# A change to a kernel

A Trainium2 kernel in raw Bass. Each change is traced through the code before it is run; then its result is given, and at the end why.

## The inputs

From the reference program:

~~~python
kernel_name = 'mk_flamingo_gated_d1_seqx_r8_e96fe5'
~~~

The reference program's inputs, by name, type and shape:

~~~text
x: float32 [16, 64, 512]
ctx_1024: float32 [16, 64, 128]
g_xattn: float32 [1]
g_ffn: float32 [1]
L0_xattn_Wq: float32 [64, 64]
L0_xattn_Wk: float32 [64, 64]
L0_xattn_Wv: float32 [64, 64]
L0_xattn_Wskip: float32 [64, 64]
L0_ffn_c1_w: float32 [16, 512]
L0_ffn_c2_w: float32 [1792, 16]
L0_ffn_w1: float32 [1792, 512]
L0_ffn_w2t: float32 [1792, 512]
~~~

## The kernel

This version passes the check below. Parts that the changes do not touch are left out, as marked.

~~~python
import concourse.bass as bass
from concourse import mybir
from contextlib import ExitStack
def flamingo_gated_layer(
    nc: bass.Bass,
    x: bass.AP,
    ctx: bass.AP,
    g_xattn: bass.AP,
    g_ffn: bass.AP,
    Wq: bass.AP,
    Wk: bass.AP,
    Wv: bass.AP,
    Wskip: bass.AP,
    c1_w: bass.AP,
    c2_w: bass.AP,
    w1: bass.AP,
    w2t: bass.AP,
    out: bass.AP,
):
# ... lines 20 to 25 left out
    P = 128
    B, C, N = x.shape
    M = ctx.shape[2]
    R = c1_w.shape[0]
    F = w1.shape[0]
    BLK = 32
    TILES = B * C // P
    PAIR = P // C
    ND = N // P
    NF = F // P
    GF = 4
    GROUPS = [(g, min(GF, NF - g)) for g in range(0, NF, GF)]
    NG = len(GROUPS)
# ... lines 39 to 44 stand in the diff
    w1_rows = w1.rearrange("(k p) n -> p k n", p=P)
    w2_rows = w2t.rearrange("(k p) n -> p k n", p=P)
    c2_rows = c2_w.rearrange("(k p) r -> p k r", p=P)
    stack = ExitStack()
    with stack:
        def sb(name, shape, dt=f32):
            return stack.enter_context(nc.sbuf_tensor(name, shape, dt))
        def bank(name):
            return stack.enter_context(nc.psum_tensor(name, [P, 512], f32))
        def sem(name):
            return stack.enter_context(nc.semaphore(name))
        w1T_hi = sb("w1T_hi", [P, ND, F], f32r)
        w1T_lo = sb("w1T_lo", [P, ND, F], f32r)
# ... lines 58 to 65 stand in the diff
        WT_lo = sb("WT_lo", [P, 2, P], f32r)
        ident = sb("ident", [P, P])
# ... lines 68 to 92 stand in the diff
        probs = sb("probs", [P, ND, PAIR, M])
        PT_hi = sb("PT_hi", [P, PAIR, N], f32r)
        PT_lo = sb("PT_lo", [P, PAIR, N], f32r)
        stats2 = sb("stats2", [P, 6])
        mv2 = sb("mv2", [P, 2])
        rstd2 = sb("rstd2", [P, 1])
        xf = sb("xf", [P, N])
        xfT_hi = sb("xfT_hi", [P, ND, P], f32r)
        xfT_lo = sb("xfT_lo", [P, ND, P], f32r)
        t_parts = sb("t_parts", [P, P], f32r)
        blk_max = sb("blk_max", [P, GW // BLK])
        is_max = sb("is_max", [P, GW], bf16)
        first = sb("first", [P, 2, GW], bf16)
        h = sb("h", [P, 2, GW])
# ... lines 107 to 113 stand in the diff
        ffn_ps = bank("ffn")
        att_ps = [bank("att0"), bank("att1")]
        s_x = [sem("x0_in"), sem("xrest_in")]
# ... lines 117 to 124 stand in the diff
        consts_ready = sem("consts_ready")
        tanh_ready = sem("tanh_ready")
        wprod_ready = sem("wprod_ready")
        whi_ready = sem("whi_ready")
        wlo_ready = sem("wlo_ready")
# ... lines 130 to 137 stand in the diff
        c2_top_ready = sem("c2_top_ready")
        c2_parts_ready = sem("c2_parts_ready")
# ... lines 140 to 147 stand in the diff
        up_lo_ready = sem("up_lo_ready")
        ctx_hi_ready = sem("ctx_hi_ready")
        ctx_lo_ready = sem("ctx_lo_ready")
        AV_done = sem("AV_done")
        AV_hi_ready = sem("AV_hi_ready")
        AV_lo_ready = sem("AV_lo_ready")
# ... lines 154 to 161 left out
        xattn_done = sem("xattn_done")
# ... lines 163 to 165 left out
        var1_ready = sem("var1_ready")
# ... lines 167 to 173 left out
        t_hi_ready = sem("t_hi_ready")
        t_ready = sem("t_ready")
# ... lines 176 to 182 left out
        hT_hi_ready = sem("hT_hi_ready")
        hT_lo_ready = sem("hT_lo_ready")
        ffn_done = sem("ffn_done")
        out_ready = sem("out_ready")
# ... lines 187 to 194 stand in the diff
            return buf[:, bass.ds(t, 1), :].rearrange("p o w -> p (o w)")
        def three_passes(ps, lhs_hi, lhs_lo, rhs_hi, rhs_lo, start=True, stop=True):
            nc.tensor.matmul(ps, lhs_hi, rhs_hi, start=start, stop=False)
            nc.tensor.matmul(ps, lhs_hi, rhs_lo, start=False, stop=False)
            return nc.tensor.matmul(ps, lhs_lo, rhs_hi, start=False, stop=stop)
        block = stack.enter_context(nc.Block())
# ... lines 201 to 229 stand in the diff
            sp.wait_ge(s_out, 16 * TILES)
        @block.gpsimd
        def _(pool):
            nc.gpsimd.memset(W_bd[:], 0.0).then_inc(zeroed, 1)
# ... lines 234 to 250 stand in the diff
                pool.wait_ge(var2_ready, t + 1)
                nc.gpsimd.tensor_tensor(rstd2[:], rstd2[:], minus_half[:], ALU.pow).then_inc(rstd2_ready, 1)
            def up_low(t):
                pool.wait_ge(up_hi_ready, t + 1)
                nc.gpsimd.tensor_tensor(up_lo[:], up[:], up_hi[:].bitcast(f32), ALU.subtract).then_inc(up_lo_ready, 1)
            def normalise(t):
                for half in range(2):
                    pool.wait_ge(inv_sum_ready, t * 2 + half + 1)
                    js = slice(half * ND // 2, (half + 1) * ND // 2)
                    cols = slice(half * ND * PAIR // 2, (half + 1) * ND * PAIR // 2)
# ... lines 261 to 280 stand in the diff
                rstd2_step(t)
        @block.scalar
        def _(act):
            act.dma_start(c2_raw[:], c2_rows).then_inc(s_c, 16)
            for r in range(REP):
# ... lines 286 to 306 stand in the diff
                    for jj in range(ND // 2):
                        for b in range(PAIR):
                            j = half * ND // 2 + jj
                            col = j * PAIR + b
                            at = (jj * PAIR + b) * M
                            last = nc.scalar.activation(probs[:, j, b, :], att_ps[half][:, at:at + M], ACT.Exp,
                                                        bias=neg_max[:, col:col + 1],
                                                        accum_out=row_sum[:, col:col + 1])
                    last.then_inc(exp_ready, 1)
            def PT_high(t):
                for b in range(PAIR):
                    act.wait_ge(probs_turned, t * 2 + b + 1)
                    nc.scalar.activation(PT_hi[:, b, :], att_ps[b][:], ACT.Copy).then_inc(PT_hi_ready, 1)
            def xfT_high(t):
                act.wait_ge(xf_turned, t + 1)
# ... lines 322 to 366 stand in the diff
        @block.vector
        def _(dve):
# ... lines 369 to 396 stand in the diff
                    w = ND * PAIR // 2
                    nc.vector.tensor_reduce(neg_max[:, half * w:(half + 1) * w],
                                            att_ps[half][:].rearrange("p (k m) -> p k m", m=M), AX.X, ALU.max,
                                            negate=True).then_inc(neg_max_ready, 1)
            def inv_sums(t):
                for half in range(2):
                    w = ND * PAIR // 2
                    dve.wait_ge(exp_ready, t * 2 + half + 1)
                    nc.vector.reciprocal(inv_sum[:, half * w:(half + 1) * w], row_sum[:, half * w:(half + 1) * w]
                                         ).then_inc(inv_sum_ready, 1)
            def PT_low(t):
                for b in range(PAIR):
                    dve.wait_ge(PT_hi_ready, t * 2 + b + 1)
                    nc.vector.tensor_tensor(PT_lo[:, b, :], att_ps[b][:], PT_hi[:, b, :].bitcast(f32), ALU.subtract
                                            ).then_inc(PT_lo_ready, 1)
            def x2_step(t):
# ... lines 413 to 422 stand in the diff
                dve.wait_ge(rstd2_ready, t + 1)
                nc.vector.tensor_scalar(xf[:], at_tile(rows, t), mv2[:, 0:1], rstd2[:], ALU.subtract, ALU.mult).then_inc(xf_ready, 1)
            def xfT_low(t):
# ... lines 426 to 436 stand in the diff
                blocks = inter_ps[g % 2][:, 0:w].rearrange("p (b i) -> p b i", i=BLK)
                nc.vector.tensor_reduce(blk_max[:, 0:w // BLK], blocks, AX.X, ALU.max).then_inc(blk_max_ready, 1)
                dve.wait_ge(blk_max_ready, n + 1)
# ... lines 440 to 445 stand in the diff
            def mask(t, g):
                w = GROUPS[g][1] * P
                n = t * NG + g
                dve.wait_ge(H_done, n + 1)
                dve.wait_ge(first_ready, n + 1)
                nc.vector.scalar_tensor_tensor(h[:, g % 2, 0:w], first[:, g % 2, 0:w], 1.0, H_ps[g % 2][:, 0:w],
                                               ALU.is_equal, ALU.mult).then_inc(h_ready, 1)
            def hT_low(t, g):
                w = GROUPS[g][1] * P
                dve.wait_ge(hT_hi_ready, t * NG + g + 1)
                nc.vector.scalar_tensor_tensor(hT_lo[:, g % 2, 0:w], turn_ps[:, 0:w], 0.0, hT_hi[:, g % 2, 0:w].bitcast(f32),
                                               ALU.max, ALU.subtract).then_inc(hT_lo_ready, 1)
            def result(t):
# ... lines 459 to 524 stand in the diff
            choose(t, 0)
            choose(t, 1)
            for g in range(NG):
                mask(t, g)
                hT_low(t, g)
                if g + 2 < NG:
                    choose(t, g + 2)
            result(t)
        @block.tensor
        def _(pe):
# ... lines 535 to 553 stand in the diff
                for b in range(PAIR):
                    for j in range(ND):
                        last = nc.tensor.transpose(att_ps[b][:, j * P:(j + 1) * P], probs[:, j, b, :], ident[:])
                    last.then_inc(probs_turned, 1)
            def xattn(t):
                pe.wait_ge(PT_lo_ready, t * 2 + 1)
# ... lines 560 to 566 stand in the diff
                pe.wait_ge(xf_ready, t + 1)
                for d in range(ND):
                    last = nc.tensor.transpose(H_ps[0][:, d * P:(d + 1) * P], xf[:, d * P:(d + 1) * P], ident[:])
                last.then_inc(xf_turned, 1)
# ... lines 571 to 579 stand in the diff
                if g == 0:
                    pe.wait_ge(t_ready, t + 1)
                if g >= 2:
                    pe.wait_ge(is_max_ready, t * NG + g - 1)
                nc.tensor.matmul(inter_ps[g % 2][:, 0:n * P], t_parts[:], c2T[:, k0 * P:(k0 + n) * P],
                                 start=True, stop=True).then_inc(inter_done, 1)
            def H(t, g):
                k0, n = GROUPS[g]
                fs = slice(k0 * P, (k0 + n) * P)
                if g >= 2:
                    pe.wait_ge(h_ready, t * NG + g - 1)
                for d in range(ND):
                    last = three_passes(H_ps[g % 2][:, 0:n * P], xfT_hi[:, d, :], xfT_lo[:, d, :], w1T_hi[:, d, fs], w1T_lo[:, d, fs],
                                        d == 0, d == ND - 1)
                last.then_inc(H_done, 1)
            def turn_h(t, g):
                pe.wait_ge(h_ready, t * NG + g + 1)
                if g >= 1:
                    pe.wait_ge(hT_lo_ready, t * NG + g)
                for k in range(GROUPS[g][1]):
                    ks = slice(k * P, (k + 1) * P)
                    last = nc.tensor.transpose(turn_ps[:, ks], h[:, g % 2, ks], ident[:])
                last.then_inc(h_turned, 1)
# ... lines 603 to 631 stand in the diff
                for k in range(n):
                    last = nc.tensor.transpose(inter_ps[g % 2][:, k * P:(k + 1) * P],
# ... lines 634 to 678 stand in the diff
            inter(t, 0)
            inter(t, 1)
            H(t, 0)
            H(t, 1)
            for g in range(NG):
                turn_h(t, g)
                if g + 2 < NG:
                    inter(t, g + 2)
                    H(t, g + 2)
                down(t, g)
_INS = ['x', 'ctx_1024', 'g_xattn', 'g_ffn', 'L0_xattn_Wq', 'L0_xattn_Wk', 'L0_xattn_Wv', 'L0_xattn_Wskip',
# ... lines 690 to 705 left out
~~~

## The check

Each version is built for the chip and then run in the instruction-level simulator with its race detector on. The run must end, and the outputs must be finite and agree with the reference within bounds. A version can fail by a data race, a semaphore race, a deadlock, NaN or inf, wrong values, a read of memory that it has not written, or a refusal by the build. The simulator fills memory that was never written with NaN and refuses most reads of bytes that still belong to an earlier tile.

## Change 1, to the kernel above

~~~diff
--- before.py
+++ after.py
@@ -39,6 +39,8 @@
     GW = GF * P
     EPS = 1e-5
     REP = P // R
+    W1_SLOTS = TILES - 1
+    W2_SLOTS = 4
     x_rows = x.rearrange("(t b) c n -> (b c) t n", b=PAIR)
     out_rows = out.rearrange("(t b) c n -> (b c) t n", b=PAIR)
     ctx_rows = ctx.rearrange("(t b) c m -> (b c) t m", b=PAIR)
@@ -58,8 +60,7 @@
         w2_hi = sb("w2_hi", [P, NF, N], f32r)
         w2_lo = sb("w2_lo", [P, NF, N], f32r)
         c2T = sb("c2T", [P, F], f32r)
-        c1T_hi = sb("c1T_hi", [P, ND * P], f32r)
-        c1T_lo = sb("c1T_lo", [P, ND * P], f32r)
+        c1T_parts = sb("c1T_parts", [P, ND, 2, P // 2], f32r)
         G_hi = sb("G_hi", [P, P], f32r)
         G_lo = sb("G_lo", [P, P], f32r)
         WT_hi = sb("WT_hi", [P, 2, P], f32r)
@@ -68,25 +69,31 @@
         doubling = sb("doubling", [P, GW], bf16)
         minus_half = sb("minus_half", [P, 1])
         eps = sb("eps", [P, 1])
+        over_n = sb("over_n", [P, 1])
+        minus_over_n = sb("minus_over_n", [P, 1])
         gates = sb("gates", [P, 2])
         tanh_g = sb("tanh_g", [P, 2])
+        W_in = sb("W_in", [P, 4, C])
         W_bd = sb("W_bd", [P, 4, P])
         c2_raw = sb("c2_raw", [P, NF, R])
-        c2_top = sb("c2_top", [P, NF, R], f32r)
-        c2_parts = sb("c2_parts", [P, NF + 1, 4, R])
-        w2_stage = sb("w2_stage", [P, 2, N])
+        w2_stage = sb("w2_stage", [P, W2_SLOTS, N])
         rows = sb("rows", [P, TILES, N])
-        stats1 = sb("stats1", [P, 6])
-        mv1 = sb("mv1", [P, 2])
+        x_sum = sb("x_sum", [P, 1])
+        neg_mean = sb("neg_mean", [P, 1])
+        square_sum = sb("square_sum", [P, 1])
+        var_eps = sb("var_eps", [P, 1])
         rstd1 = sb("rstd1", [P, 1])
+        centred = sb("centred", [P, N])
         up = sb("up", [P, N])
         up_hi = sb("up_hi", [P, N], f32r)
         up_lo = sb("up_lo", [P, N], f32r)
         ctx_all = sb("ctx_all", [P, TILES, M])
-        ctx_hi = sb("ctx_hi", [P, PAIR * M], f32r)
-        ctx_lo = sb("ctx_lo", [P, PAIR * M], f32r)
-        AV_hi = sb("AV_hi", [P, 4, P], f32r)
-        AV_lo = sb("AV_lo", [P, 4, P], f32r)
+        ctx_hi = sb("ctx_hi", [P, M], f32r)
+        ctx_lo = sb("ctx_lo", [P, M], f32r)
+        A_hi = sb("A_hi", [P, PAIR * M], f32r)
+        A_lo = sb("A_lo", [P, PAIR * M], f32r)
+        v_hi = sb("v_hi", [P, 2 * PAIR, C], f32r)
+        v_lo = sb("v_lo", [P, 2 * PAIR, C], f32r)
         neg_max = sb("neg_max", [P, ND * PAIR])
         row_sum = sb("row_sum", [P, ND * PAIR])
         inv_sum = sb("inv_sum", [P, ND * PAIR])
@@ -107,7 +114,7 @@
         hT_hi = sb("hT_hi", [P, 2, GW], f32r)
         hT_lo = sb("hT_lo", [P, 2, GW], f32r)
         c1_rep = xf
-        w1_stage = h
+        c2_parts = h[:].rearrange("p a b -> p (a b)")[:, 0:(NF + 1) * 4 * R].rearrange("p (k a r) -> p k a r", a=4, r=R)
         inter_ps = [bank("inter0"), bank("inter1")]
         H_ps = [bank("H0"), bank("H1")]
         turn_ps = bank("turn")
@@ -117,8 +124,8 @@
         s_small = sem("small_in")
         s_c = sem("c_in")
         s_ctx = sem("ctx_in")
-        s_w1 = [sem("w1_even_in"), sem("w1_odd_in")]
-        s_w2 = [sem("w2_even_in"), sem("w2_odd_in")]
+        s_w1 = [sem(f"w1_slot{n}_in") for n in range(W1_SLOTS)]
+        s_w2 = [sem(f"w2_slot{n}_in") for n in range(W2_SLOTS)]
         s_out = sem("out_written")
         zeroed = sem("zeroed")
         ident_ready = sem("ident_ready")
@@ -130,8 +137,10 @@
         w1_turned = sem("w1_turned")
         w1_hi_ready = sem("w1_hi_ready")
         w1_lo_ready = sem("w1_lo_ready")
+        W_bd_ready = sem("W_bd_ready")
         w2_hi_ready = sem("w2_hi_ready")
-        w2_lo_ready = sem("w2_lo_ready")
+        w2_lo_even_ready = sem("w2_lo_even_ready")
+        w2_lo_odd_ready = sem("w2_lo_odd_ready")
         c1_turned = sem("c1_turned")
         c1_hi_ready = sem("c1_hi_ready")
         c1_lo_ready = sem("c1_lo_ready")
@@ -140,8 +149,10 @@
         c2_turned = sem("c2_turned")
         c2_ready = sem("c2_ready")
         consts2_ready = sem("consts2_ready")
-        stats1_ready = sem("stats1_ready")
-        mv1_ready = sem("mv1_ready")
+        x_sum_ready = sem("x_sum_ready")
+        neg_mean_ready = sem("neg_mean_ready")
+        centred_ready = sem("centred_ready")
+        square_sum_ready = sem("square_sum_ready")
         rstd1_ready = sem("rstd1_ready")
         up_ready = sem("up_ready")
         up_hi_ready = sem("up_hi_ready")
@@ -187,8 +198,11 @@
         def wait_past(eng, semaphore, n):
             if not isinstance(n, int) or n > 0:
                 eng.wait_ge(semaphore, n)
+        CONSTS = 9
         def flat(buf):
             return buf[:].rearrange("p a b -> p (a b)")
+        def flat2(ap):
+            return ap.rearrange("p a b -> p (a b)")
         def chunks(ps):
             return ps[:].rearrange("p (d f) -> p d f", d=ND)
         def at_tile(buf, t):
@@ -201,29 +215,24 @@
         @block.sync
         def _(sp):
             sp.dma_start(rows[:, 0, :], x_rows[:, 0, :]).then_inc(s_x[0], 16)
-            sp.wait_ge(zeroed, 1)
             for n, w in enumerate((Wk, Wq, Wv, Wskip)):
                 for b in range(PAIR):
-                    sp.dma_start(W_bd[b * C:(b + 1) * C, n, b * C:(b + 1) * C], w).then_inc(s_small, 16)
+                    sp.dma_start(W_in[b * C:(b + 1) * C, n, :], w).then_inc(s_small, 16)
             sp.dma_start(ctx_all[:], ctx_rows).then_inc(s_ctx, 16)
-            def load_w1(k, slot):
-                sp.dma_start(w1_stage[:, slot, :], w1_rows[:, bass.ds(k, 1), :].rearrange("p o n -> p (o n)")
-                             ).then_inc(s_w1[slot], 16)
-            def load_w2(k, slot):
-                sp.dma_start(w2_stage[:, slot, :], w2_rows[:, bass.ds(k, 1), :].rearrange("p o n -> p (o n)")
-                             ).then_inc(s_w2[slot], 16)
-            for slot in range(2):
-                load_w1(slot, slot)
-            for slot in range(2):
-                load_w2(slot, slot)
-            sp.dma_start(rows[:, 1:, :], x_rows[:, 1:, :]).then_inc(s_x[1], 16)
-            with sp.Fori(1, NF // 2) as i:
-                for slot in range(2):
-                    sp.wait_ge(w1_turned, i * 2 + slot - 1)
-                    load_w1(i * 2 + slot, slot)
-                for slot in range(2):
-                    sp.wait_ge(w2_lo_ready, i * 2 + slot - 1)
-                    load_w2(i * 2 + slot, slot)
+            for k in range(NF):
+                slot = k % W1_SLOTS
+                if k >= W1_SLOTS:
+                    sp.wait_ge(w1_turned, k - W1_SLOTS + 1)
+                sp.dma_start(rows[:, 1 + slot, :], w1_rows[:, k, :]).then_inc(s_w1[slot], 16)
+            for k in range(NF):
+                slot = k % W2_SLOTS
+                if k >= W2_SLOTS:
+                    sp.wait_ge(w2_lo_odd_ready if k % 2 else w2_lo_even_ready, (k - W2_SLOTS) // 2 + 1)
+                sp.dma_start(w2_stage[:, slot, :], w2_rows[:, k, :]).then_inc(s_w2[slot], 16)
+                if k == 7:
+                    sp.wait_ge(w1_turned, NF)
+                    sp.dma_start(rows[:, 1, :], x_rows[:, 1, :]).then_inc(s_x[1], 16)
+            sp.dma_start(rows[:, 2:, :], x_rows[:, 2:, :]).then_inc(s_x[1], 16)
             with sp.Fori(0, TILES) as t:
                 sp.wait_ge(out_ready, t + 1)
                 sp.dma_start(out_rows[:, bass.ds(t, 1), :], rows[:, bass.ds(t, 1), :]).then_inc(s_out, 16)
@@ -234,17 +243,27 @@
             nc.gpsimd.memset(ident[:], 0.0).then_inc(zeroed, 1)
             nc.gpsimd.memset(minus_half[:], -0.5).then_inc(consts_ready, 1)
             nc.gpsimd.memset(eps[:], EPS).then_inc(consts_ready, 1)
-            nc.gpsimd.memset(ctx_hi[:].bitcast(f32), 0.0).then_inc(consts_ready, 1)
-            nc.gpsimd.memset(ctx_lo[:].bitcast(f32), 0.0).then_inc(consts_ready, 1)
+            nc.gpsimd.memset(over_n[:], 1.0 / N).then_inc(consts_ready, 1)
+            nc.gpsimd.memset(minus_over_n[:], -1.0 / N).then_inc(consts_ready, 1)
             nc.gpsimd.memset(c2_parts[:, NF, :, :], 0.0).then_inc(consts_ready, 1)
+            for buf in (A_hi[:], A_lo[:], v_hi[:], v_lo[:]):
+                nc.gpsimd.memset(buf.bitcast(f32), 0.0).then_inc(consts_ready, 1)
             pool.wait_ge(zeroed, 2)
             nc.gpsimd.affine_select(out=ident[:], in_=ident[:], compare_op=ALU.not_equal, fill=1.0, base=0,
                                     pattern=[[-1, P]], channel_multiplier=1).then_inc(ident_ready, 1)
+            def mean1(t):
+                pool.wait_ge(x_sum_ready, t + 1)
+                nc.gpsimd.tensor_tensor(neg_mean[:], x_sum[:], minus_over_n[:], ALU.mult).then_inc(neg_mean_ready, 1)
             def rstd1_step(t):
-                pool.wait_ge(mv1_ready, t + 1)
-                nc.gpsimd.tensor_tensor(rstd1[:], mv1[:, 1:2], eps[:], ALU.add).then_inc(var1_ready, 1)
-                pool.wait_ge(var1_ready, t + 1)
-                nc.gpsimd.tensor_tensor(rstd1[:], rstd1[:], minus_half[:], ALU.pow).then_inc(rstd1_ready, 1)
+                pool.wait_ge(square_sum_ready, t + 1)
+                nc.gpsimd.tensor_tensor(var_eps[:], square_sum[:], over_n[:], ALU.mult).then_inc(var1_ready, 1)
+                pool.wait_ge(var1_ready, t * 2 + 1)
+                nc.gpsimd.tensor_tensor(var_eps[:], var_eps[:], eps[:], ALU.add).then_inc(var1_ready, 1)
+                pool.wait_ge(var1_ready, t * 2 + 2)
+                nc.gpsimd.tensor_tensor(rstd1[:], var_eps[:], minus_half[:], ALU.pow).then_inc(rstd1_ready, 1)
+            def ctx_low(t):
+                pool.wait_ge(ctx_hi_ready, t + 1)
+                nc.gpsimd.tensor_tensor(ctx_lo[:], at_tile(ctx_all, t), ctx_hi[:].bitcast(f32), ALU.subtract).then_inc(ctx_lo_ready, 1)
             def rstd2_step(t):
                 pool.wait_ge(mv2_ready, t + 1)
                 nc.gpsimd.tensor_tensor(rstd2[:], mv2[:, 1:2], eps[:], ALU.add).then_inc(var2_ready, 1)
@@ -261,20 +280,25 @@
                     pr = probs[:, js, :, :].rearrange("p j b m -> p (j b) m")
                     nc.gpsimd.tensor_tensor(pr, pr, inv_sum[:, cols].unsqueeze(2).to_broadcast([P, ND * PAIR // 2, M]),
                                             ALU.mult).then_inc(probs_ready, 1)
-            pool.wait_ge(consts_ready, 5)
+            def w2_low(k):
+                slot = k % W2_SLOTS
+                pool.wait_ge(w2_hi_ready, k + 1)
+                nc.gpsimd.tensor_tensor(w2_lo[:, k, :], w2_stage[:, slot, :], w2_hi[:, k, :].bitcast(f32),
+                                        ALU.subtract).then_inc(w2_lo_even_ready, 1)
+            pool.wait_ge(consts_ready, CONSTS)
+            mean1(0)
+            ctx_low(0)
             rstd1_step(0)
             up_low(0)
             normalise(0)
+            for k in (0, 2):
+                w2_low(k)
             rstd2_step(0)
-            with pool.Fori(0, NF // 2) as i:
-                for slot in range(2):
-                    k = i * 2 + slot
-                    pool.wait_ge(s_w2[slot], i * 16 + 16)
-                    nc.gpsimd.tensor_copy(at_tile(w2_hi, k), w2_stage[:, slot, :]).then_inc(w2_hi_ready, 1)
-                    pool.wait_ge(w2_hi_ready, k + 1)
-                    nc.gpsimd.tensor_tensor(at_tile(w2_lo, k), w2_stage[:, slot, :], at_tile(w2_hi, k).bitcast(f32),
-                                            ALU.subtract).then_inc(w2_lo_ready, 1)
+            for k in range(4, NF, 2):
+                w2_low(k)
             with pool.Fori(1, TILES) as t:
+                ctx_low(t)
+                mean1(t)
                 rstd1_step(t)
                 up_low(t)
                 normalise(t)
@@ -286,21 +310,26 @@
                 act.dma_start(c1_rep[r * R:(r + 1) * R, :], c1_w).then_inc(s_c, 16)
             act.dma_start(gates[:, 0:1], g_xattn.unsqueeze(0).to_broadcast([P, 1])).then_inc(s_c, 16)
             act.dma_start(gates[:, 1:2], g_ffn.unsqueeze(0).to_broadcast([P, 1])).then_inc(s_c, 16)
-            act.wait_ge(s_c, 16 * (3 + REP))
-            nc.scalar.activation(tanh_g[:], gates[:], ACT.Tanh).then_inc(tanh_ready, 1)
-            def up_high(t):
+            def norm1(t):
+                nc.scalar.activation(centred[:], at_tile(rows, t), ACT.Copy, accum_out=x_sum[:]).then_inc(x_sum_ready, 1)
+                ctx_high(t)
+                act.wait_ge(neg_mean_ready, t + 1)
+                nc.scalar.activation(centred[:], at_tile(rows, t), ACT.Identity, bias=neg_mean[:]).then_inc(centred_ready, 1)
+                act.wait_ge(centred_ready, t + 1)
+                nc.scalar.activation(up[:], centred[:], ACT.Square, accum_out=square_sum[:]).then_inc(square_sum_ready, 1)
+                act.wait_ge(rstd1_ready, t + 1)
+                nc.scalar.activation(up[:], centred[:], ACT.Copy, scale=rstd1[:]).then_inc(up_ready, 1)
                 act.wait_ge(up_ready, t + 1)
-                wait_past(act, xattn_done, t)
                 nc.scalar.activation(up_hi[:], up[:], ACT.Copy).then_inc(up_hi_ready, 1)
             def ctx_high(t):
-                wait_past(act, AV_done, t)
-                for b in range(PAIR):
-                    rs, cs = slice(b * C, (b + 1) * C), slice(b * M, (b + 1) * M)
-                    last = nc.scalar.activation(ctx_hi[rs, cs], at_tile(ctx_all, t)[rs, :], ACT.Copy)
-                last.then_inc(ctx_hi_ready, 1)
+                nc.scalar.activation(ctx_hi[:], at_tile(ctx_all, t), ACT.Copy).then_inc(ctx_hi_ready, 1)
             def AV_high(t):
                 act.wait_ge(AV_done, t + 1)
-                nc.scalar.activation(flat(AV_hi), att_ps[0][:], ACT.Copy).then_inc(AV_hi_ready, 1)
+                for b in range(PAIR):
+                    rs = slice(b * C, (b + 1) * C)
+                    nc.scalar.activation(A_hi[rs, b * M:(b + 1) * M], att_ps[0][rs, 0:M], ACT.Copy)
+                nc.scalar.activation(v_hi[:, 0:2 * PAIR:PAIR + 1, :], att_ps[0][:, M:2 * M].rearrange("p (b c) -> p b c", b=PAIR),
+                                     ACT.Copy).then_inc(AV_hi_ready, 1)
             def exps(t):
                 for half in range(2):
                     act.wait_ge(neg_max_ready, t * 2 + half + 1)
@@ -322,45 +351,60 @@
                 nc.scalar.activation(flat(xfT_hi), H_ps[0][:], ACT.Copy).then_inc(xfT_hi_ready, 1)
             def t_high(t):
                 act.wait_ge(t_done, t + 1)
-                nc.scalar.activation(t_parts[0:C, :], inter_ps[0][0:C, 0:P], ACT.Copy).then_inc(t_hi_ready, 1)
+                nc.scalar.activation(t_parts[:], inter_ps[0][:, 0:P], ACT.Copy).then_inc(t_hi_ready, 1)
             def hT_high(t, g):
                 w = GROUPS[g][1] * P
                 act.wait_ge(h_turned, t * NG + g + 1)
                 nc.scalar.activation(hT_hi[:, g % 2, 0:w], turn_ps[:, 0:w], ACT.Relu).then_inc(hT_hi_ready, 1)
+            def w1_high(k0, k1):
+                for k in range(k0, k1):
+                    act.wait_ge(w1_turned, k + 1)
+                    nc.scalar.activation(w1T_hi[:, :, k * P:(k + 1) * P], chunks(H_ps[k % 2]), ACT.Copy).then_inc(w1_hi_ready, 1)
+            def w2_high(k0, k1):
+                for k in range(k0, k1):
+                    slot = k % W2_SLOTS
+                    act.wait_ge(s_w2[slot], 16 * (k // W2_SLOTS + 1))
+                    nc.scalar.activation(w2_hi[:, k, :], w2_stage[:, slot, :], ACT.Copy).then_inc(w2_hi_ready, 1)
+            act.wait_ge(s_x[0], 16)
+            act.wait_ge(s_ctx, 16)
+            norm1(0)
             act.wait_ge(wprod_ready, 1)
             nc.scalar.activation(G_hi[:], H_ps[0][:, 0:P], ACT.Copy, scale=float(C) ** -0.5).then_inc(whi_ready, 1)
             act.wait_ge(wprod_ready, 2)
             nc.scalar.activation(flat(WT_hi), H_ps[1][:, 0:2 * P], ACT.Copy).then_inc(whi_ready, 1)
+            act.wait_ge(consts_ready, CONSTS)
+            AV_high(0)
             act.wait_ge(c1_turned, 1)
-            nc.scalar.activation(c1T_hi[:], turn_ps[:], ACT.Copy).then_inc(c1_hi_ready, 1)
-            act.wait_ge(s_ctx, 16)
-            act.wait_ge(consts_ready, 5)
-            ctx_high(0)
-            up_high(0)
-            AV_high(0)
+            nc.scalar.activation(c1T_parts[:, :, 0, :], chunks(turn_ps)[:, :, 0:P // 2], ACT.Copy).then_inc(c1_hi_ready, 1)
+            act.wait_ge(s_c, 16 * (3 + REP))
+            nc.scalar.activation(tanh_g[:], gates[:], ACT.Tanh).then_inc(tanh_ready, 1)
+            w1_high(0, 2)
             exps(0)
+            w1_high(2, 7)
             for g, (k0, n) in enumerate(GROUPS):
                 act.wait_ge(c2_turned, g + 1)
-                nc.scalar.activation(c2T[:, k0 * P:(k0 + n) * P], inter_ps[g % 2][:, 0:n * P], ACT.Copy).then_inc(c2_ready, 1)
+                for half in range(2):
+                    last = nc.scalar.activation(c2T[half * C:(half + 1) * C, k0 * P:(k0 + n) * P], inter_ps[g % 2][0:C, 0:n * P],
+                                                ACT.Copy)
+                last.then_inc(c2_ready, 1)
             PT_high(0)
+            w1_high(7, NF)
+            w2_high(0, 6)
             xfT_high(0)
+            w2_high(6, 10)
             t_high(0)
-            with act.Fori(0, NF // 2) as i:
-                for slot in range(2):
-                    k = i * 2 + slot
-                    act.wait_ge(w1_turned, k + 1)
-                    nc.scalar.activation(w1T_hi[:, :, bass.ds(k * P, P)], chunks(H_ps[slot]), ACT.Copy).then_inc(w1_hi_ready, 1)
+            w2_high(10, NF)
+            act.wait_ge(s_x[1], 32)
             with act.Fori(0, TILES - 1) as t:
-                ctx_high(t + 1)
-                up_high(t + 1)
+                norm1(t + 1)
                 AV_high(t + 1)
                 hT_high(t, 0)
+                hT_high(t, 1)
                 exps(t + 1)
-                hT_high(t, 1)
                 PT_high(t + 1)
                 hT_high(t, 2)
+                hT_high(t, 3)
                 xfT_high(t + 1)
-                hT_high(t, 3)
                 t_high(t + 1)
             for g in range(NG):
                 hT_high(TILES - 1, g)
@@ -369,28 +413,13 @@
             nc.vector.memset(doubling[:], 2.0).then_inc(consts2_ready, 1)
             dve.wait_ge(consts2_ready, 1)
             nc.vector.memset(doubling[:].rearrange("p (b i) -> p b i", i=BLK)[:, :, 0:1], 0.0).then_inc(consts2_ready, 1)
-            nc.vector.memset(t_parts[C:P, :].bitcast(f32), 0.0).then_inc(consts2_ready, 1)
-            def norm1(t):
-                one_more = t + 1 if isinstance(t, int) else nc.vector.to_reg(t + 1)
-                nc.vector.bn_stats(stats1[:], at_tile(rows, t)).then_inc(stats1_ready, 1)
-                dve.wait_ge(consts2_ready, 3)
-                dve.wait_ge(stats1_ready, one_more)
-                nc.vector.bn_aggr(mv1[:], stats1[:]).then_inc(mv1_ready, 1)
-            def up_step(t):
-                dve.wait_ge(rstd1_ready, t + 1)
-                wait_past(dve, up_lo_ready, t)
-                nc.vector.tensor_scalar(up[:], at_tile(rows, t), mv1[:, 0:1], rstd1[:], ALU.subtract, ALU.mult).then_inc(up_ready, 1)
-            def ctx_low(t):
-                dve.wait_ge(ctx_hi_ready, t + 1)
-                wait_past(dve, AV_done, t)
+            def AV_low(t):
+                dve.wait_ge(AV_hi_ready, t + 1)
                 for b in range(PAIR):
                     rs, cs = slice(b * C, (b + 1) * C), slice(b * M, (b + 1) * M)
-                    last = nc.vector.tensor_tensor(ctx_lo[rs, cs], at_tile(ctx_all, t)[rs, :], ctx_hi[rs, cs].bitcast(f32),
-                                                   ALU.subtract)
-                last.then_inc(ctx_lo_ready, 1)
-            def AV_low(t):
-                dve.wait_ge(AV_hi_ready, t + 1)
-                nc.vector.tensor_tensor(flat(AV_lo), att_ps[0][:], flat(AV_hi).bitcast(f32), ALU.subtract).then_inc(AV_lo_ready, 1)
+                    nc.vector.tensor_tensor(A_lo[rs, cs], att_ps[0][rs, 0:M], A_hi[rs, cs].bitcast(f32), ALU.subtract)
+                nc.vector.tensor_tensor(v_lo[:, 0:2 * PAIR:PAIR + 1, :], att_ps[0][:, M:2 * M].rearrange("p (b c) -> p b c", b=PAIR),
+                                        v_hi[:, 0:2 * PAIR:PAIR + 1, :].bitcast(f32), ALU.subtract).then_inc(AV_lo_ready, 1)
             def row_max(t):
                 dve.wait_ge(energy_done, t + 1)
                 for half in range(2):
@@ -413,10 +442,10 @@
                 dve.wait_ge(xattn_done, t + 1)
                 nc.vector.scalar_tensor_tensor(at_tile(rows, t), att_ps[0][:], tanh_g[:, 0:1], at_tile(rows, t),
                                                ALU.mult, ALU.add).then_inc(x2_ready, 1)
-                dve.wait_ge(consts2_ready, 3)
+                dve.wait_ge(consts2_ready, 2)
                 dve.wait_ge(x2_ready, t + 1)
                 nc.vector.bn_stats(stats2[:], at_tile(rows, t)).then_inc(stats2_ready, 1)
-                dve.wait_ge(consts2_ready, 3)
+                dve.wait_ge(consts2_ready, 2)
                 dve.wait_ge(stats2_ready, t + 1)
                 nc.vector.bn_aggr(mv2[:], stats2[:]).then_inc(mv2_ready, 1)
             def xf_step(t):
@@ -426,11 +455,24 @@
                 dve.wait_ge(xfT_hi_ready, t + 1)
                 nc.vector.tensor_tensor(flat(xfT_lo), H_ps[0][:], flat(xfT_hi).bitcast(f32), ALU.subtract).then_inc(xfT_lo_ready, 1)
             def t_low(t):
-                dve.wait_ge(t_hi_ready, t + 1)
-                rs = slice(C // 2, C)
-                nc.vector.tensor_tensor(t_parts[rs, :], inter_ps[0][rs, 0:P], t_parts[rs, :].bitcast(f32), ALU.subtract
-                                        ).then_inc(t_ready, 1)
+                for rs in (slice(P // 4, P // 2), slice(3 * P // 4, P)):
+                    last = nc.vector.tensor_tensor(t_parts[rs, :], inter_ps[0][rs, 0:P], t_parts[rs, :].bitcast(f32), ALU.subtract)
+                last.then_inc(t_ready, 1)
+            def w1_low(k0, k1):
+                for k in range(k0, k1):
+                    ks = slice(k * P, (k + 1) * P)
+                    dve.wait_ge(w1_hi_ready, k + 1)
+                    nc.vector.tensor_tensor(w1T_lo[:, :, ks], chunks(H_ps[k % 2]), w1T_hi[:, :, ks].bitcast(f32), ALU.subtract
+                                            ).then_inc(w1_lo_ready, 1)
+            def w2_low(k0, k1):
+                for k in range(k0, k1, 2):
+                    dve.wait_ge(w2_hi_ready, k + 1)
+                    nc.vector.tensor_tensor(w2_lo[:, k, :], w2_stage[:, k % W2_SLOTS, :], w2_hi[:, k, :].bitcast(f32), ALU.subtract
+                                            ).then_inc(w2_lo_odd_ready, 1)
             def choose(t, g):
+                find_max(t, g)
+                scan(t, g)
+            def find_max(t, g):
                 w = GROUPS[g][1] * P
                 n = t * NG + g
                 dve.wait_ge(inter_done, n + 1)
@@ -440,6 +482,9 @@
                 nc.vector.tensor_tensor(is_max[:, 0:w].rearrange("p (b i) -> p b i", i=BLK), blocks,
                                         blk_max[:, 0:w // BLK].unsqueeze(2).to_broadcast([P, w // BLK, BLK]),
                                         ALU.is_equal).then_inc(is_max_ready, 1)
+            def scan(t, g):
+                w = GROUPS[g][1] * P
+                n = t * NG + g
                 dve.wait_ge(is_max_ready, n + 1)
                 nc.vector.tensor_tensor_scan(first[:, g % 2, 0:w], doubling[:, 0:w], is_max[:, 0:w], 0.0,
                                              ALU.mult, ALU.add).then_inc(first_ready, 1)
@@ -459,66 +504,64 @@
                 dve.wait_ge(ffn_done, t + 1)
                 nc.vector.scalar_tensor_tensor(at_tile(rows, t), ffn_ps[:], tanh_g[:, 1:2], at_tile(rows, t),
                                                ALU.mult, ALU.add).then_inc(out_ready, 1)
-            dve.wait_ge(s_x[0], 16)
-            norm1(0)
-            up_step(0)
-            dve.wait_ge(consts_ready, 5)
-            ctx_low(0)
-            dve.wait_ge(s_c, 16 * (3 + REP))
-            nc.vector.tensor_copy(c2_top[:], c2_raw[:]).then_inc(c2_top_ready, 1)
-            dve.wait_ge(c2_top_ready, 1)
-            for part in range(4):
-                if part % 2 == 0:
-                    nc.vector.tensor_copy(c2_parts[:, 0:NF, part, :], c2_top[:].bitcast(f32)).then_inc(c2_parts_ready, 1)
-                else:
-                    nc.vector.tensor_tensor(c2_parts[:, 0:NF, part, :], c2_raw[:], c2_top[:].bitcast(f32), ALU.subtract
-                                            ).then_inc(c2_parts_ready, 1)
+            nc.vector.memset(W_bd[:], 0.0).then_inc(consts2_ready, 1)
+            dve.wait_ge(consts2_ready, 3)
+            dve.wait_ge(s_small, 16 * 4 * PAIR)
+            for b in range(PAIR):
+                rs = slice(b * C, (b + 1) * C)
+                nc.vector.tensor_copy(W_bd[rs, :, b * C:(b + 1) * C], W_in[rs, :, :]).then_inc(W_bd_ready, 1)
+            dve.wait_ge(s_c, 16)
+            for part in (0, 2):
+                nc.vector.tensor_copy(c2_parts[:, 0:NF, part, :].bitcast(f32r), c2_raw[:]).then_inc(c2_parts_ready, 1)
+            dve.wait_ge(c2_parts_ready, 1)
+            for part in (1, 3):
+                nc.vector.tensor_tensor(c2_parts[:, 0:NF, part, :], c2_raw[:], c2_parts[:, 0:NF, 0, :], ALU.subtract
+                                        ).then_inc(c2_parts_ready, 1)
             dve.wait_ge(whi_ready, 1)
             nc.vector.scalar_tensor_tensor(G_lo[:], H_ps[0][:, 0:P], float(C) ** -0.5, G_hi[:].bitcast(f32),
                                            ALU.mult, ALU.subtract).then_inc(wlo_ready, 1)
             dve.wait_ge(whi_ready, 2)
             nc.vector.tensor_tensor(flat(WT_lo), H_ps[1][:, 0:2 * P], flat(WT_hi).bitcast(f32), ALU.subtract).then_inc(wlo_ready, 1)
+            dve.wait_ge(consts_ready, CONSTS)
+            AV_low(0)
             dve.wait_ge(c1_hi_ready, 1)
-            nc.vector.tensor_tensor(c1T_lo[:], turn_ps[:], c1T_hi[:].bitcast(f32), ALU.subtract).then_inc(c1_lo_ready, 1)
-            AV_low(0)
+            nc.vector.tensor_tensor(c1T_parts[:, :, 1, :], chunks(turn_ps)[:, :, P // 2:P], c1T_parts[:, :, 0, :].bitcast(f32),
+                                    ALU.subtract).then_inc(c1_lo_ready, 1)
+            w1_low(0, 2)
             row_max(0)
             inv_sums(0)
+            w1_low(2, 7)
             PT_low(0)
             dve.wait_ge(tanh_ready, 1)
+            w1_low(7, NF)
             x2_step(0)
+            w2_low(1, 6)
             xf_step(0)
             xfT_low(0)
+            w2_low(7, 10)
             t_low(0)
-            with dve.Fori(0, NF // 2) as i:
-                for slot in range(2):
-                    k = i * 2 + slot
-                    dve.wait_ge(w1_hi_ready, k + 1)
-                    nc.vector.tensor_tensor(w1T_lo[:, :, bass.ds(k * P, P)], chunks(H_ps[slot]),
-                                            w1T_hi[:, :, bass.ds(k * P, P)].bitcast(f32), ALU.subtract).then_inc(w1_lo_ready, 1)
-            dve.wait_ge(s_x[1], 16)
+            w2_low(11, NF)
             with dve.Fori(0, TILES - 1) as t:
-                norm1(t + 1)
-                ctx_low(t + 1)
                 choose(t, 0)
-                up_step(t + 1)
-                choose(t, 1)
+                mask(t, 0)
+                find_max(t, 1)
                 AV_low(t + 1)
-                mask(t, 0)
+                hT_low(t, 0)
+                scan(t, 1)
                 mask(t, 1)
                 row_max(t + 1)
-                hT_low(t, 0)
+                hT_low(t, 1)
                 choose(t, 2)
                 inv_sums(t + 1)
                 mask(t, 2)
-                hT_low(t, 1)
                 PT_low(t + 1)
                 choose(t, 3)
+                hT_low(t, 2)
+                mask(t, 3)
                 x2_step(t + 1)
-                mask(t, 3)
-                hT_low(t, 2)
                 xf_step(t + 1)
+                hT_low(t, 3)
                 xfT_low(t + 1)
-                hT_low(t, 3)
                 t_low(t + 1)
                 result(t)
             t = TILES - 1
@@ -535,19 +578,15 @@
             def AV(t):
                 pe.wait_ge(ctx_lo_ready, t + 1)
                 wait_past(pe, x2_ready, t)
-                three_passes(att_ps[0][:, 0:PAIR * M], G_hi[:], G_lo[:], ctx_hi[:], ctx_lo[:])
-                for b in range(PAIR):
-                    ms = slice(b * M, (b + 1) * M)
-                    cs = slice((PAIR + b) * P, (PAIR + b + 1) * P)
-                    last = three_passes(att_ps[0][:, cs], ctx_hi[:, ms], ctx_lo[:, ms], WT_hi[:, 0, :], WT_lo[:, 0, :])
-                last.then_inc(AV_done, 1)
+                three_passes(att_ps[0][:, 0:M], G_hi[:], G_lo[:], ctx_hi[:], ctx_lo[:])
+                three_passes(att_ps[0][:, M:2 * M], ctx_hi[:], ctx_lo[:], WT_hi[:, 0, :], WT_lo[:, 0, :]).then_inc(AV_done, 1)
             def energy(t):
                 pe.wait_ge(AV_lo_ready, t + 1)
                 pe.wait_ge(up_lo_ready, t + 1)
                 for j in range(ND):
                     js = slice(j * P, (j + 1) * P)
                     cs = slice(j % 2 * PAIR * M, (j % 2 + 1) * PAIR * M)
-                    last = three_passes(att_ps[j // 2][:, cs], up_hi[:, js], up_lo[:, js], AV_hi[:, 0:PAIR, :], AV_lo[:, 0:PAIR, :])
+                    last = three_passes(att_ps[j // 2][:, cs], up_hi[:, js], up_lo[:, js], A_hi[:], A_lo[:])
                 last.then_inc(energy_done, 1)
             def turn_probs(t):
                 pe.wait_ge(probs_ready, t * 2 + 2)
@@ -560,7 +599,8 @@
                 three_passes(att_ps[0][:], WT_hi[:, 1, :], WT_lo[:, 1, :], up_hi[:], up_lo[:], True, False)
                 for b in range(PAIR):
                     pe.wait_ge(PT_lo_ready, t * 2 + b + 1)
-                    last = three_passes(att_ps[0][:], AV_hi[:, PAIR + b, :], AV_lo[:, PAIR + b, :], PT_hi[:, b, :], PT_lo[:, b, :],
+                    vs = slice(PAIR * b, PAIR * (b + 1))
+                    last = three_passes(att_ps[0][:], flat2(v_hi[:, vs, :]), flat2(v_lo[:, vs, :]), PT_hi[:, b, :], PT_lo[:, b, :],
                                         False, b == PAIR - 1)
                 last.then_inc(xattn_done, 1)
             def turn_xf(t):
@@ -571,9 +611,9 @@
             def low_rank(t):
                 pe.wait_ge(xfT_lo_ready, t + 1)
                 for d in range(ND):
-                    ds = slice(d * P, (d + 1) * P)
-                    last = three_passes(inter_ps[0][:, 0:P], c1T_hi[:, ds], c1T_lo[:, ds], xfT_hi[:, d, :], xfT_lo[:, d, :],
-                                        d == 0, d == ND - 1)
+                    c1 = flat2(c1T_parts[:, d, :, :])
+                    nc.tensor.matmul(inter_ps[0][:, 0:P], c1, xfT_hi[:, d, :], start=d == 0, stop=False)
+                    last = nc.tensor.matmul(inter_ps[0][:, 0:P], c1, xfT_lo[:, d, :], start=False, stop=d == ND - 1)
                 last.then_inc(t_done, 1)
             def inter(t, g):
                 k0, n = GROUPS[g]
@@ -603,29 +643,40 @@
             def down(t, g):
                 k0, n = GROUPS[g]
                 pe.wait_ge(hT_lo_ready, t * NG + g + 1)
-                pe.wait_ge(w2_lo_ready, k0 + n)
+                pe.wait_ge(w2_lo_even_ready, (k0 + n) // 2)
+                pe.wait_ge(w2_lo_odd_ready, (k0 + n) // 2)
                 for k in range(n):
                     ks = slice(k * P, (k + 1) * P)
                     last = three_passes(ffn_ps[:], hT_hi[:, g % 2, ks], hT_lo[:, g % 2, ks], w2_hi[:, k0 + k, :], w2_lo[:, k0 + k, :],
                                         k0 + k == 0, k0 + k == NF - 1)
                 if g == NG - 1:
                     last.then_inc(ffn_done, 1)
+            def turn_w1(k0, k1):
+                for k in range(k0, k1):
+                    slot = k % W1_SLOTS
+                    pe.wait_ge(s_w1[slot], 16 * (k // W1_SLOTS + 1))
+                    if k >= 2:
+                        pe.wait_ge(w1_lo_ready, k - 1)
+                    for d in range(ND):
+                        last = nc.tensor.transpose(H_ps[k % 2][:, d * P:(d + 1) * P], rows[:, 1 + slot, d * P:(d + 1) * P], ident[:])
+                    last.then_inc(w1_turned, 1)
             pe.wait_ge(ident_ready, 1)
-            pe.wait_ge(consts2_ready, 3)
-            pe.wait_ge(s_small, 16 * 4 * PAIR)
+            pe.wait_ge(W_bd_ready, 2)
             nc.tensor.matmul(H_ps[0][:, 0:P], W_bd[:, 0, :], W_bd[:, 1, :], start=True, stop=True).then_inc(wprod_ready, 1)
             for n in range(2):
                 last = nc.tensor.transpose(H_ps[1][:, n * P:(n + 1) * P], W_bd[:, 2 + n, :], ident[:])
             last.then_inc(wprod_ready, 1)
+            pe.wait_ge(wlo_ready, 2)
+            AV(0)
             pe.wait_ge(s_c, 16 * (3 + REP))
             for d in range(ND):
                 last = nc.tensor.transpose(turn_ps[:, d * P:(d + 1) * P], c1_rep[:, d * P:(d + 1) * P], ident[:])
             last.then_inc(c1_turned, 1)
-            pe.wait_ge(wlo_ready, 2)
-            AV(0)
+            turn_w1(0, 2)
             energy(0)
+            turn_w1(2, 7)
             pe.wait_ge(c2_parts_ready, 4)
-            pe.wait_ge(consts_ready, 5)
+            pe.wait_ge(consts_ready, CONSTS)
             for g, (k0, n) in enumerate(GROUPS):
                 if g >= 2:
                     pe.wait_ge(c2_ready, g - 1)
@@ -634,45 +685,35 @@
                                                c2_parts[:, k0 + k:k0 + k + 2, :, :].rearrange("p k a r -> p (k a r)"), ident[:])
                 last.then_inc(c2_turned, 1)
             turn_probs(0)
+            turn_w1(7, 10)
             xattn(0)
+            turn_w1(10, NF)
+            pe.wait_ge(w1_lo_ready, NF)
             turn_xf(0)
             pe.wait_ge(c1_lo_ready, 1)
             pe.wait_ge(c2_ready, NG)
             low_rank(0)
-            for k in range(2):
-                pe.wait_ge(s_w1[k], 16)
-                for d in range(ND):
-                    last = nc.tensor.transpose(H_ps[k][:, d * P:(d + 1) * P], w1_stage[:, k, d * P:(d + 1) * P], ident[:])
-                last.then_inc(w1_turned, 1)
-            with pe.Fori(1, NF // 2) as i:
-                for slot in range(2):
-                    pe.wait_ge(s_w1[slot], i * 16 + 16)
-                    pe.wait_ge(w1_lo_ready, i * 2 + slot - 1)
-                    for d in range(ND):
-                        last = nc.tensor.transpose(H_ps[slot][:, d * P:(d + 1) * P], w1_stage[:, slot, d * P:(d + 1) * P], ident[:])
-                    last.then_inc(w1_turned, 1)
-            pe.wait_ge(w1_lo_ready, NF)
             with pe.Fori(0, TILES - 1) as t:
                 inter(t, 0)
                 inter(t, 1)
+                H(t, 0)
                 AV(t + 1)
-                H(t, 0)
+                turn_h(t, 0)
                 H(t, 1)
+                inter(t, 2)
                 energy(t + 1)
-                turn_h(t, 0)
-                inter(t, 2)
+                turn_h(t, 1)
+                inter(t, 3)
+                down(t, 0)
                 H(t, 2)
-                down(t, 0)
-                turn_h(t, 1)
                 turn_probs(t + 1)
-                inter(t, 3)
+                turn_h(t, 2)
                 H(t, 3)
                 xattn(t + 1)
                 down(t, 1)
-                turn_h(t, 2)
+                turn_h(t, 3)
+                turn_xf(t + 1)
                 down(t, 2)
-                turn_xf(t + 1)
-                turn_h(t, 3)
                 low_rank(t + 1)
                 down(t, 3)
             t = TILES - 1
~~~

### Trace

1. The diff in order.
- Constants: W1_SLOTS = TILES - 1 and W2_SLOTS = 4.
- Buffers: c1T_parts, W_in, W2_SLOTS-deep w2_stage, x_sum, neg_mean, square_sum, var_eps, centred, A_hi/A_lo and v_hi/v_lo. `c2_parts` becomes a view of h.
- Semaphores: one per w1 and w2 slot, W_bd_ready, even/odd w2_lo, and those of the new norm1 chain. CONSTS = 9.
- SP: small weights go to W_in, w1 is staged in rows[:, 1 + slot], w2 cycles through 4 slots, and x tiles follow.
- Pool: more memsets, mean1, a three-step rstd1, ctx_low, and even w2_low.
- ACT: norm1, AV_high into diagonal blocks, t_high on all partitions, w1_high, w2_high, and a new order.
- DVE: the t_parts memset goes, AV_low changes, t_low is rewritten, and w1_low and odd w2_low are added. choose is split, and a memset of W_bd and copies from W_in are added.
- PE: narrower AV, low_rank in two passes, turn_w1, and a new order.

2. SP w1 staging. Load k waits `w1_turned >= k - W1_SLOTS + 1`, so turn k - W1_SLOTS has read the slot. PE waits `16 * (k // W1_SLOTS + 1)` on the slot's own semaphore, and at most one load per slot is in flight. The x load into rows[:, 1] follows `sp.wait_ge(w1_turned, NF)`, and rows[:, 2:] comes later on the same sequencer. ACT waits for s_x[1] at 32, the sum of both loads. Closed.

3. SP w2 staging. k=4 waits even >= 1 (tile 0), k=5 odd >= 1 (tile 1), k=7 odd >= 2 (tile 3), k=8 even >= 3 (tile 4), and k=11 odd >= 4 (tile 7). Each low step waits for its high step, so both readers of the slot have finished. Even and odd counters each have one incrementing engine. Closed.

4. Does the prologue deadlock? ACT's w2_high(0, 6) needs tile 0 lowered by Pool after normalise(0) and tile 1 lowered by DVE after x2_step(0); neither needs a later ACT step. w2_high(6, 10) needs tiles 2 and 4 from Pool, and tiles 3 and 5 from DVE's w2_low(1, 6). SP's stop at k = 7 needs only w1_turned, which PE reaches before turn_xf(0). No cycle is visible.

5. Pool constants. The consts_ready increments are minus_half, eps, over_n, minus_over_n and c2_parts (5), plus four buffers: 9, equal to CONSTS. PE waits for 9 before reading c2_parts, and ACT and DVE wait for 9 before AV_high(0) and AV_low(0). Closed.

6. W_bd. The Pool line `nc.gpsimd.memset(W_bd[:], 0.0).then_inc(zeroed, 1)` is printed just above the gpsimd hunk, outside its range: that hunk begins at old line 234 with the ident memset. The retained `pool.wait_ge(zeroed, 2)` also counts it. The memset therefore stays.

DVE now adds `nc.vector.memset(W_bd[:], 0.0).then_inc(consts2_ready, 1)`. Before it on DVE stand only the memsets of `doubling` and a wait on consts2_ready, which DVE itself increments. Could DVE be ordered behind Pool by some wait? The only wait that tied W_bd's other writers to Pool was SP's `sp.wait_ge(zeroed, 1)`, and the diff removes it. The next DVE waits are consts2_ready 3 (DVE's own), s_small (DMAs into W_in, which no longer wait for zeroed) and then the copies `nc.vector.tensor_copy(W_bd[rs, :, b * C:(b + 1) * C], W_in[rs, :, :])`.

Pool is never waited for. Two engines write the same W_bd bytes, both as memsets and as memset against copies, with nothing between them. The Trainium skill's architecture page says engines have separate instruction streams that meet only through semaphores. This is an unordered write pair on every schedule, although both memsets write zeros and the values would probably survive.

7. W_bd readers. PE waits ident_ready 1, which Pool raises after its zeroed wait of 2, so PE's reads follow Pool's memset. It also waits W_bd_ready 2, one increment per half. That covers the readers and leaves the two writers as in step 6.

8. t_low. The old body began with `dve.wait_ge(t_hi_ready, t + 1)`, and that line is deleted. The new body goes straight to `nc.vector.tensor_tensor(t_parts[rs, :], inter_ps[0][rs, 0:P], t_parts[rs, :].bitcast(f32), ALU.subtract)`. Is the wait supplied by a caller? In the prologue, DVE before t_low(0) has w2_low(7, 10), whose last wait is w2_hi_ready >= 10. ACT raises that count in w2_high(6, 10), just ahead of t_high(0), so it says nothing about t_high.

In the loop, t_low(t + 1) follows xfT_low(t + 1), whose wait is xfT_hi_ready. That fires before low_rank(t + 1) has even run, because low_rank waits xfT_lo_ready. Hence DVE can read inter_ps[0] while PE writes it and ACT reads it, and can read and write t_parts against ACT's `nc.scalar.activation(t_parts[:], ...)`. The removed memset also leaves no earlier writer of t_parts for tile 0. The Trainium skill's PSUM page adds that two engines in one bank and quadrant collide.

9. norm1 reuse. up_hi lost its xattn_done wait, but ACT reaches norm1(t + 1) only after t_high(t), which waits t_done(t), a PE step after xattn(t). ctx_hi and v_hi are protected by the same chain. Closed.

10. c2_parts in h. The first mask write to h comes in the loop after H_done, and PE's c2 transposes precede H in PE order. With matmuls completing in program order, that reuse is ordered.

11. Weighing. Two holes remain: W_bd has two unordered writers at the very start, and t_low has no wait for t_high or for PE's low_rank. The first is met earliest and on every schedule. The second could also show as stale or unwritten t_parts, but it comes much later. The forecast is a report from the race detector on W_bd between Pool and DVE.

Verdict before the run: it fails with a data race (chance of passing: 3 in 100).

### Result

The version failed with a data race.

~~~text
RaceCondition: Single-core race (core 0)
WRITE(W_bd) without proper synchronization with prior op WRITE(W_bd) which is Pool instruction #5, but this WRITE is only synchronized with Pool instructions through #4.
Prior Instruction I-134 :  PL Memset out=[dt.float32@W_bd_set:[[512, 128], [1, 512]]] mode=Const constant=0  update:S[zeroed]++1
Current Instruction I-442 : DVE Memset out=[dt.float32@W_bd_set:[[512, 128], [1, 512]]] mode=Const constant=0  update:S[consts2_ready]++1
~~~

## Trying a fix

Step 6 found it: I-134, Pool's memset of W_bd, and I-442, DVE's added one, are unordered. DVE keeps the clearing; `zeroed` then counts one. Step 8's missing `t_hi_ready` wait returns, and DVE's `s_c` wait counts every DMA sharing it, since 16 need not mean c2_raw.

~~~diff
--- before.py
+++ after.py
@@ -240,5 +240,4 @@
         @block.gpsimd
         def _(pool):
-            nc.gpsimd.memset(W_bd[:], 0.0).then_inc(zeroed, 1)
             nc.gpsimd.memset(ident[:], 0.0).then_inc(zeroed, 1)
             nc.gpsimd.memset(minus_half[:], -0.5).then_inc(consts_ready, 1)
@@ -249,5 +248,5 @@
             for buf in (A_hi[:], A_lo[:], v_hi[:], v_lo[:]):
                 nc.gpsimd.memset(buf.bitcast(f32), 0.0).then_inc(consts_ready, 1)
-            pool.wait_ge(zeroed, 2)
+            pool.wait_ge(zeroed, 1)
             nc.gpsimd.affine_select(out=ident[:], in_=ident[:], compare_op=ALU.not_equal, fill=1.0, base=0,
                                     pattern=[[-1, P]], channel_multiplier=1).then_inc(ident_ready, 1)
@@ -456,4 +455,5 @@
                 nc.vector.tensor_tensor(flat(xfT_lo), H_ps[0][:], flat(xfT_hi).bitcast(f32), ALU.subtract).then_inc(xfT_lo_ready, 1)
             def t_low(t):
+                dve.wait_ge(t_hi_ready, t + 1)
                 for rs in (slice(P // 4, P // 2), slice(3 * P // 4, P)):
                     last = nc.vector.tensor_tensor(t_parts[rs, :], inter_ps[0][rs, 0:P], t_parts[rs, :].bitcast(f32), ALU.subtract)
@@ -511,5 +511,5 @@
                 rs = slice(b * C, (b + 1) * C)
                 nc.vector.tensor_copy(W_bd[rs, :, b * C:(b + 1) * C], W_in[rs, :, :]).then_inc(W_bd_ready, 1)
-            dve.wait_ge(s_c, 16)
+            dve.wait_ge(s_c, 16 * (3 + REP))
             for part in (0, 2):
                 nc.vector.tensor_copy(c2_parts[:, 0:NF, part, :].bitcast(f32r), c2_raw[:]).then_inc(c2_parts_ready, 1)
~~~

W_bd is cleared and filled by DVE alone, and `consts2_ready` still reaches 3. Pool's wait for 1 matches the single remaining `zeroed` increment. The two restored waits wait on ACT work that does not depend on DVE's later steps, so no cycle appears. The remaining risk is a second race or a wrong count in the long reordered prologue or loop, which the early stop hid; the orders traced by hand close. Chance of passing: 80 in 100.

The patched version passed the check.

The run confirms that the four edits together give no race, deadlock or wrong value in the simulator; the patched version was not run on a chip. It cures the `W_bd` fault, and `W_in` staging stays. The restored `t_hi_ready` and full `s_c` waits were not tested alone. The `s_c` wait gives up overlap of the c2 split with the c1 and gate loads, which a semaphore for `c2_raw` alone would keep.

## Why change 1 failed

The rule comes from the message and the Trainium skill's architecture page: engines run separate streams, joined only by semaphores, so equal values do not order two writers. In the earlier kernel SP's `sp.wait_ge(zeroed, 1)` held the weight DMAs into `W_bd` behind Pool.

On a chip the two zero writes agree, but DVE's `tensor_copy` into `W_bd` is equally unordered with Pool's memset, which could erase weights if it landed later. The copies wait for the `s_small` DMAs, so harm is possible but not settled (not run).

The trace in hindsight. Step 6 decided it, and it holds. Its remark that the values "would probably survive" is a guess about timing that the result does not settle.

Step 8's fault is real in the code but was never reported: the checker stopped first, and the patched version restores `dve.wait_ge(t_hi_ready, t + 1)`.

The trace missed one hazard: `dve.wait_ge(s_c, 16)` is meant to guard `c2_raw`, yet 3 + REP DMAs increment `s_c`, and nothing orders their increments across DMA engines, so other loads can help to fill the count. Step 11's "Two holes remain" is therefore one short. The patched version waits for all of them; no run showed this hazard by itself.

The failing run settles nothing in steps 2 to 5, 7, 9 and 10. The pass agrees with their finding that those orders close, for the patched version as a whole.

To carry over. When a buffer's initialisation is added on another engine, check that the old initialiser is gone or still ordered before the new writer, especially where the same change deletes the wait that tied the old writers together.
